# Semaphore accounting for the block-inverse reload in the delta-rule phase, on the Scalar engine's side

A Trainium2 kernel in raw Bass, reviewed for correctness before it was run.

## The reference

~~~python
import numpy as np
import jax
import jax.numpy as jnp
def _softmax(x, axis=-1):
    return jax.nn.softmax(x, axis=axis)
def _gelu(x):
    return jax.nn.gelu(x, approximate=True)
def _silu(x):
    return jax.nn.silu(x)
def _sigmoid(x):
    return jax.nn.sigmoid(x)
def _layernorm(x, axis=-1, eps=1e-05):
    m = jnp.mean(x, axis=axis, keepdims=True)
    v = jnp.var(x, axis=axis, keepdims=True)
    return (x - m) / jnp.sqrt(v + eps)
def _scatter_add(tgt, idx, src, axis=0):
    return tgt.at[idx].add(src)
def _segment_sum(src, seg, n):
    return jax.ops.segment_sum(src, seg, n)
kernel_name = 'mk_seq_postln_d1_jaxref_r4_0bc02e'
def setup_inputs(seed: int=0):
    np.random.seed(seed)
    _w = jnp.asarray
    def _L0_attn_setup():
        import jax, jax.numpy as jnp
        import numpy as np
        B, T, D = (2, 512, 256)
        H, Kd = (16, 64)
        KS = 4
        PROJ = H * Kd
        def _causal_dwconv(x, w, b):
            C = x.shape[-1]
            y = jax.lax.conv_general_dilated(x.transpose(0, 2, 1), w, window_strides=(1,), padding=[(w.shape[-1] - 1, 0)], feature_group_count=C)
            return y.transpose(0, 2, 1) + b
        def _gated_delta_rule(q, k, v, g, beta):
            b, t, h, kd = q.shape
            S0 = jnp.zeros((b, h, kd, kd), q.dtype)
            def step(S, inp):
                q_t, k_t, v_t, g_t, b_t = inp
                Sk = jnp.einsum('bhkv,bhk->bhv', S, k_t)
                delta = jnp.einsum('bhv,bhk->bhkv', v_t, k_t) - jnp.einsum('bhv,bhk->bhkv', Sk, k_t)
                S = jnp.exp(g_t)[..., None, None] * S + b_t[..., None, None] * delta
                o_t = jnp.einsum('bhkv,bhk->bhv', S, q_t)
                return (S, o_t)
            xs = (q.transpose(1, 0, 2, 3), k.transpose(1, 0, 2, 3), v.transpose(1, 0, 2, 3), g.transpose(1, 0, 2), beta.transpose(1, 0, 2))
            _, o = jax.lax.scan(step, S0, xs)
            return o.transpose(1, 0, 2, 3)
        key = jax.random.key(seed)
        ks = jax.random.split(key, 12)
        s = 0.02
        inp = {'x': jax.random.normal(ks[0], (B, T, D), jnp.float32), 'Wq': jax.random.normal(ks[1], (PROJ, D), jnp.float32) * s, 'Wk': jax.random.normal(ks[2], (PROJ, D), jnp.float32) * s, 'Wv': jax.random.normal(ks[3], (PROJ, D), jnp.float32) * s, 'Wo': jax.random.normal(ks[4], (D, PROJ), jnp.float32) * s, 'Wg': jax.random.normal(ks[5], (H, D), jnp.float32) * s, 'Wb': jax.random.normal(ks[6], (H, D), jnp.float32) * s, 'cq_w': jax.random.normal(ks[7], (PROJ, 1, KS), jnp.float32) * s, 'cq_b': jnp.zeros((PROJ,), jnp.float32), 'ck_w': jax.random.normal(ks[8], (PROJ, 1, KS), jnp.float32) * s, 'ck_b': jnp.zeros((PROJ,), jnp.float32), 'cv_w': jax.random.normal(ks[9], (PROJ, 1, KS), jnp.float32) * s, 'cv_b': jnp.zeros((PROJ,), jnp.float32)}
        return inp
    _L0_attn_in = _L0_attn_setup()
    def _L0_ffn_setup():
        import jax, jax.numpy as jnp
        import numpy as np
        E = 64
        K = 6
        CAP = 128
        ROUTE_SCALE = 1.0
        key = jax.random.key(seed)
        ks = jax.random.split(key, 9)
        B, S, D, I = (2, 256, 256, 176)
        SI = 2 * I
        s = 0.02
        return {'x': jax.random.normal(ks[0], (B, S, D), jnp.float32), 'gate_w': jax.random.normal(ks[1], (E, D), jnp.float32) * s, 'gate_b': jnp.zeros((E,), jnp.float32), 'w1': jax.random.normal(ks[2], (E, I, D), jnp.float32) * s, 'w2': jax.random.normal(ks[3], (E, D, I), jnp.float32) * s, 'w3': jax.random.normal(ks[4], (E, I, D), jnp.float32) * s, 'ws1': jax.random.normal(ks[5], (SI, D), jnp.float32) * s, 'ws2': jax.random.normal(ks[6], (D, SI), jnp.float32) * s, 'ws3': jax.random.normal(ks[7], (SI, D), jnp.float32) * s}
    _L0_ffn_in = _L0_ffn_setup()
    _d = {'L0_attn_x': _L0_attn_in['x'], 'L0_attn_Wq': _L0_attn_in['Wq'], 'L0_attn_Wk': _L0_attn_in['Wk'], 'L0_attn_Wv': _L0_attn_in['Wv'], 'L0_attn_Wo': _L0_attn_in['Wo'], 'L0_attn_Wg': _L0_attn_in['Wg'], 'L0_attn_Wb': _L0_attn_in['Wb'], 'L0_attn_cq_w': _L0_attn_in['cq_w'], 'L0_attn_cq_b': _L0_attn_in['cq_b'], 'L0_attn_ck_w': _L0_attn_in['ck_w'], 'L0_attn_ck_b': _L0_attn_in['ck_b'], 'L0_attn_cv_w': _L0_attn_in['cv_w'], 'L0_attn_cv_b': _L0_attn_in['cv_b'], 'L0_ffn_gate_w': _L0_ffn_in['gate_w'], 'L0_ffn_gate_b': _L0_ffn_in['gate_b'], 'L0_ffn_w1': _L0_ffn_in['w1'], 'L0_ffn_w2': _L0_ffn_in['w2'], 'L0_ffn_w3': _L0_ffn_in['w3'], 'L0_ffn_ws1': _L0_ffn_in['ws1'], 'L0_ffn_ws2': _L0_ffn_in['ws2'], 'L0_ffn_ws3': _L0_ffn_in['ws3']}
    _x0 = _d['L0_attn_x']
    _d['L0_attn_x'] = jax.random.normal(jax.random.fold_in(jax.random.key(seed), 1), (2, 2048, 256), dtype=_x0.dtype)
    del _x0
    return _d
def reference(L0_attn_x, L0_attn_Wq, L0_attn_Wk, L0_attn_Wv, L0_attn_Wo, L0_attn_Wg, L0_attn_Wb, L0_attn_cq_w, L0_attn_cq_b, L0_attn_ck_w, L0_attn_ck_b, L0_attn_cv_w, L0_attn_cv_b, L0_ffn_gate_w, L0_ffn_gate_b, L0_ffn_w1, L0_ffn_w2, L0_ffn_w3, L0_ffn_ws1, L0_ffn_ws2, L0_ffn_ws3):
    def _L0_attn_ref(x, Wq, Wk, Wv, Wo, Wg, Wb, cq_w, cq_b, ck_w, ck_b, cv_w, cv_b):
        import jax, jax.numpy as jnp
        import numpy as np
        B, T, D = (2, 512, 256)
        H, Kd = (16, 64)
        KS = 4
        PROJ = H * Kd
        def _causal_dwconv(x, w, b):
            C = x.shape[-1]
            y = jax.lax.conv_general_dilated(x.transpose(0, 2, 1), w, window_strides=(1,), padding=[(w.shape[-1] - 1, 0)], feature_group_count=C)
            return y.transpose(0, 2, 1) + b
        def _gated_delta_rule(q, k, v, g, beta):
            b, t, h, kd = q.shape
            S0 = jnp.zeros((b, h, kd, kd), q.dtype)
            def step(S, inp):
                q_t, k_t, v_t, g_t, b_t = inp
                Sk = jnp.einsum('bhkv,bhk->bhv', S, k_t)
                delta = jnp.einsum('bhv,bhk->bhkv', v_t, k_t) - jnp.einsum('bhv,bhk->bhkv', Sk, k_t)
                S = jnp.exp(g_t)[..., None, None] * S + b_t[..., None, None] * delta
                o_t = jnp.einsum('bhkv,bhk->bhv', S, q_t)
                return (S, o_t)
            xs = (q.transpose(1, 0, 2, 3), k.transpose(1, 0, 2, 3), v.transpose(1, 0, 2, 3), g.transpose(1, 0, 2), beta.transpose(1, 0, 2))
            _, o = jax.lax.scan(step, S0, xs)
            return o.transpose(1, 0, 2, 3)
        b, t, d = x.shape
        q = x @ Wq.T
        k = x @ Wk.T
        v = x @ Wv.T
        q = _causal_dwconv(q, cq_w, cq_b)
        k = _causal_dwconv(k, ck_w, ck_b)
        v = _causal_dwconv(v, cv_w, cv_b)
        g = jax.nn.log_sigmoid(x @ Wg.T)
        beta = jax.nn.sigmoid(x @ Wb.T)
        q = q.reshape(b, t, H, Kd)
        k = k.reshape(b, t, H, Kd)
        v = v.reshape(b, t, H, Kd)
        k = k / jnp.clip(jnp.linalg.norm(k, axis=-1, keepdims=True), 1e-12, None)
        q = q * Kd ** (-0.5)
        o = _gated_delta_rule(q, k, v, g, beta)
        o = o.reshape(b, t, H * Kd)
        return o @ Wo.T
    def _L0_ffn_ref(x, gate_w, gate_b, w1, w2, w3, ws1, ws2, ws3):
        import jax, jax.numpy as jnp
        import numpy as np
        E = 64
        K = 6
        CAP = 128
        ROUTE_SCALE = 1.0
        shape = x.shape
        D = shape[-1]
        xf = x.reshape(-1, D)
        T = xf.shape[0]
        scores = jax.nn.softmax(xf @ gate_w.T, axis=-1)
        _, idx = jax.lax.top_k(scores + gate_b, K)
        weights = jnp.take_along_axis(scores, idx, axis=1) * ROUTE_SCALE
        flat_e = idx.reshape(-1)
        order = jnp.argsort(flat_e)
        se = flat_e[order]
        counts = jnp.bincount(flat_e, length=E)
        starts = jnp.cumsum(counts) - counts
        pos = jnp.arange(T * K) - starts[se]
        tok = order // K
        xb = jnp.zeros((E, CAP, D), xf.dtype).at[se, pos].set(xf[tok], mode='drop')
        h = jax.nn.silu(jnp.einsum('ecd,eid->eci', xb, w1)) * jnp.einsum('ecd,eid->eci', xb, w3)
        yb = jnp.einsum('eci,edi->ecd', h, w2)
        valid = (pos < CAP).astype(xf.dtype)
        contrib = yb[se, jnp.minimum(pos, CAP - 1)]
        wf = weights.reshape(-1)[order] * valid
        y = jnp.zeros_like(xf).at[tok].add(contrib * wf[:, None])
        z = jax.nn.silu(xf @ ws1.T) * (xf @ ws3.T) @ ws2.T
        return (y + z).reshape(shape)
    x = L0_attn_x
    x = _layernorm(x + _L0_attn_ref(x, L0_attn_Wq, L0_attn_Wk, L0_attn_Wv, L0_attn_Wo, L0_attn_Wg, L0_attn_Wb, L0_attn_cq_w, L0_attn_cq_b, L0_attn_ck_w, L0_attn_ck_b, L0_attn_cv_w, L0_attn_cv_b), axis=-1)
    x = _layernorm(x + _L0_ffn_ref(x, L0_ffn_gate_w, L0_ffn_gate_b, L0_ffn_w1, L0_ffn_w2, L0_ffn_w3, L0_ffn_ws1, L0_ffn_ws2, L0_ffn_ws3), axis=-1)
    return x
_drawn_inputs = setup_inputs
def setup_inputs(seed=0):
    import zlib
    import numpy as np
    out = dict(_drawn_inputs(seed))
    spreads = {'L0_attn_cq_b': (0.0, 0.8),
     'L0_attn_ck_b': (0.0, 0.8),
     'L0_attn_cv_b': (0.0, 0.8),
     'L0_ffn_gate_b': (0.0, 0.8)}
    factors = {'L0_attn_Wq': 8.0,
     'L0_attn_Wk': 8.0,
     'L0_attn_Wv': 8.0,
     'L0_attn_Wo': 8.0,
     'L0_attn_Wg': 8.0,
     'L0_attn_Wb': 8.0,
     'L0_attn_cq_w': 8.0,
     'L0_attn_ck_w': 8.0,
     'L0_attn_cv_w': 8.0,
     'L0_ffn_gate_w': 8.0,
     'L0_ffn_w1': 8.0,
     'L0_ffn_w2': 8.0,
     'L0_ffn_w3': 8.0,
     'L0_ffn_ws1': 2.889,
     'L0_ffn_ws2': 2.864,
     'L0_ffn_ws3': 2.859}
    for name, (base, spread) in spreads.items():
        noise = np.random.default_rng([zlib.crc32(name.encode()), seed]).standard_normal(out[name].shape)
        drawn = base * np.exp(spread * noise) if base else spread * noise
        out[name] = jnp.asarray(drawn.astype(out[name].dtype))
    for name, factor in factors.items():
        out[name] = (out[name] * factor).astype(out[name].dtype)
    return out
~~~

## The kernel before

This version failed with a semaphore race:

~~~text
SemaphoreRace: Activation (I-23744) waits for semaphore $135 d_xd_in0 >= 32, which can be met by SP (I-495) (incremented it to 16), SP (I-496) (incremented it to 32) and also by SP (I-497) (incremented it to 48), SP (I-498) (incremented it to 64): on hardware the wait may pass after either.
~~~

Parts that the change does not touch are left out, as marked.

~~~python
from contextlib import ExitStack
import concourse.bass as bass
from concourse import mybir
F32 = mybir.dt.float32
I32 = mybir.dt.int32
ALU = mybir.AluOpType
ACT = mybir.ActivationFunctionType
AX = mybir.AxisListType
NB, T, D = 2, 2048, 256
H, HD = 16, 64
NPAIR = H // 2
NTOK = NB * T
NTILE = NTOK // 128
C = 64
TAPS = 4
SPAN = 256
NSPAN = T // SPAN
NM = NSPAN * NPAIR
NG = NM // 2
SUB = 16
LANE = SUB * C + SUB
UNIT = C // SUB * LANE
REGION = 32 * UNIT
WCOLS = 2 * 3 * 128 + C
E, K, CAP, I = 64, 6, 128, 176
SI = 2 * I
NSLOT = E * CAP
EPS = 1e-5
NEG = -1e30
BIG = 3e38
C_ID, C_INCL, C_SUF, C_ONES, C_SAME, C_SWAP, C_OFF, C_EYE, C_STRICT, C_REST, C_END = (
# ... lines 32 to 40 left out
def gates_phase(nc, a, s):
    sem = s.sem
    with ExitStack() as own:
        def sb(name, cols):
            return own.enter_context(nc.sbuf_tensor(f"gates_{name}", [128, cols], F32))
        def bank(name, banks=1):
            return own.enter_context(nc.psum_tensor(f"gates_{name}", [128, 512 * banks], F32))
# ... lines 48 to 52 left out
        ROWS = (128 + NTOK) * D // 128
# ... lines 54 to 165 left out
def delta_phase(nc, a, s):
    sem = s.sem
    with ExitStack() as own:
        def sb(name, cols):
            return own.enter_context(nc.sbuf_tensor(f"delta_{name}", [128, cols], F32))
        def two(name, cols):
            return [sb(f"{name}{i}", cols) for i in range(2)]
        def bank(name, banks=1):
            return own.enter_context(nc.psum_tensor(f"delta_{name}", [128, 512 * banks], F32))
# ... lines 175 to 189 left out
        kb_in, x_out, xt_out, o_out = sem("d_kb_in"), both("x_out"), both("xt_out"), both("o_out")
        xd_in, xdt_in = both("xd_in"), both("xdt_in")
        proj_k, proj_v, proj_q = sem("d_proj_k"), sem("d_proj_v"), sem("d_proj_q")
        turned, prods, ks, qs, tr, ds, pu = (sem(f"d_{n}") for n in ("turned", "prods", "ks", "qs", "tr", "ds", "pu"))
# ... lines 194 to 206 left out
        QUADS = [(b, h) for b in range(NB) for h in range(2)]
        SLOTS = NM + 7
# ... lines 209 to 221 left out
        def _(sp):
# ... lines 223 to 255 left out
            def store_inverse(group):
                if group >= 2:
                    sp.wait_ge(xd_in[0], 64 * (group - 1))
                    sp.wait_ge(xd_in[1], 64 * (group - 1))
                sp.wait_ge(subst, 30 * (group + 1))
                sp.dma_start(bass.AP(s.x_scratch[group % 2], 0, [[LANE, 128], [C, SUB], [1, SUB]]),
                             view(xi, 0, (SUB, SUB), (1, SUB))).then_inc(x_out[group % 2], 16)
            def load_inverse(m):
# ... lines 264 to 272 left out
                for sh in range(2):
                    sp.dma_start(view(xd[e], 0, (C, 8), (1, C), parts=half(sh)),
                                 bass.AP(s.x_scratch[group % 2], (e * 16 + sh * 8) * UNIT,
                                         [[C, C], [UNIT, 8], [1, C]])).then_inc(xd_in[e], 16)
                    sp.dma_start(view(xd[e], 1024, (C, 4), (1, C), parts=half(sh ^ 1)),
                                 bass.AP(s.x_scratch[group % 2], (e * 16 + sh * 8 + 4) * UNIT,
                                         [[C, C], [UNIT, 4], [1, C]])).then_inc(xd_in[e], 16)
            def store_o(group):
                src, at = o[group % 2], first_pair(group) * 128 * NTOK + group * 2 // NPAIR * SPAN
# ... lines 282 to 312 left out
        def _(pe):
# ... lines 314 to 386 left out
            def inverse_rx(m):
                pe.wait_ge(rt_out, m + 1)
                pe.wait_ge(xd_in[m % 2], 64 * (m // 2 + 1))
                for c in range(4):
                    for b, h in QUADS:
# ... lines 392 to 476 left out
                if is_macro(m):
                    project(m, 0, proj_k)
                if one:
                    chain_solve(*one)
                if is_macro(before):
                    turn_keys(before)
                    turn_values(before, (0, 1))
                if one:
                    chain_update(*one)
                if is_macro(before):
                    exponents(before)
                if is_macro(before):
                    turn_values(before, (2, 3))
                if is_macro(mi):
                    inverse_r(mi)
                if two_:
                    chain_state(*two_)
                if is_macro(m):
                    project(m, 1, proj_v)
                if two_:
                    chain_solve(*two_)
                if is_macro(mi):
                    inverse_rx(mi)
                if two_:
                    chain_update(*two_)
                if is_macro(m):
                    project(m, 2, proj_q)
                if is_macro(mi):
                    inverse_ry1(mi)
                if is_macro(before):
                    products(before)
                if is_macro(mi):
                    inverse_ry2(mi)
        @block.vector
        def _(ve):
            def conv(m, i, tapped, done, taps=(2, 1, 0)):
                e = m % 2
                out = view(kq[e], i * 512, (256, 2), (1, 256))
                for tap in taps:
                    if tap == 2:
                        ve.wait_ge(tapped, m + 1)
                        ve.wait_ge(carried, m + 1)
                    else:
                        ve.wait_ge(done, 3 * m + 2 - tap)
                    column = (m % NPAIR * 3 + i) * (TAPS + 1) + tap
                    ve.scalar_tensor_tensor(out, view(hist[e], i * 2 * 518 + tap, (259, 2), (1, 256)),
                                            cw[:, column:column + 1], out, ALU.mult, ALU.add).then_inc(done, 1)
            def conv_values(m):
                e = m % 2
                out = view(yv[e], 0, (256, 2), (1, 256))
                for tap in (2, 1):
                    if tap == 2:
                        ve.wait_ge(tap_v, m + 1)
                        ve.wait_ge(carried, m + 1)
                    else:
                        ve.wait_ge(conv_v, 2 * m + 1)
                    column = (m % NPAIR * 3 + 2) * (TAPS + 1) + tap
                    ve.scalar_tensor_tensor(out, view(hist[e], 518 + tap, (259, 2), (1, 256)),
                                            cw[:, column:column + 1], out, ALU.mult, ALU.add).then_inc(conv_v, 1)
            def gate(m):
                e = m % 2
                ve.wait_ge(eg_in[e], 32 * (m // 2 + 1))
                ve.wait_ge(conv_k, 3 * m + 3)
                ve.wait_ge(conv_q, 3 * m + 3)
                if m >= 8:
                    ve.wait_ge(ds, (m // 2 - 3) * 4)
                ve.tensor_tensor(view(kqg, ring(m), (512, 2), (C, 8), (1, C)), view(kq[e], 0, (512, 2), (C, 8), (1, C)),
                                 view(eg[e], 0, (1, 2), (C + 1, 8), (1, C)), ALU.mult).then_inc(gated, 1)
            def lengths(m):
                ve.wait_ge(squared, m + 1)
                if m >= 1:
                    ve.wait_ge(small, m)
                ve.tensor_reduce(n2[:, :], view(sq, 0, (C, 8), (1, C)), AX.X, ALU.add).then_inc(norms, 1)
            def inverse_lengths(m):
                ve.wait_ge(clipped, m + 1)
                ve.reciprocal(rn[:, :], n2[:, :]).then_inc(recip, 1)
            def mask(m):
                e = m % 2
                ve.wait_ge(prods, m + 1)
                ve.wait_ge(weighted, m + 1)
                if m >= 8:
                    ve.wait_ge(pu, (m // 2 - 3) * 4)
                ve.tensor_tensor(view(kkq, ring(m), (C, 8), (512, 2), (1, C)), view(p_xy, 0, (128, 8), (C, 2), (1, C)),
                                 view(ex[e], 0, (C + 1, 8), (1, 2), (1, C)), ALU.mult).then_inc(masked, 1)
            def substitute(group, rows):
                for row in rows:
                    i, left, at = row + 1, SUB - 1 - row, group * 30 + row * 2
                    if row == 0:
                        ve.wait_ge(kb_in, 16 * (group + 1))
                        ve.wait_ge(xi_set, group + 1)
                    else:
                        ve.wait_ge(subst, at)
                    ve.tensor_tensor(view(outer, 0, (left, i), (1, left)), view(xi, row, (SUB, i), (0, left)),
                                     view(kb, row * SUB + row + 1, (0, i), (1, left)), ALU.mult).then_inc(subst, 1)
                    ve.wait_ge(subst, at + 1)
                    ve.tensor_tensor(view(xi, row + 1, (SUB, i), (1, left)), view(xi, row + 1, (SUB, i), (1, left)),
                                     view(outer, 0, (left, i), (1, left)), ALU.subtract).then_inc(subst, 1)
            def horner(m, product, first, done, flipped=False):
                dims = (C, 4), (1, C - first)
                ve.wait_ge(product, m + 1)
                ve.tensor_tensor(view(kkq, ring(m) + first, (256, 2), *dims),
                                 view(xd[m % 2], first, (1024 if flipped else 256, 2), *dims),
                                 view(p_i, first, (512, 2), *dims), ALU.subtract).then_inc(done, 1)
            def residual(group, c):
                n = group * 4 + c
                ve.wait_ge(ks, n + 1)
                if c == 0:
                    ve.wait_ge(vp_out, 8 * (group * 2 + 2))
                ve.tensor_tensor(view(r, 0, (128, 2), (C, 2), (1, C)),
                                 view(kpv, ring(group * 2) + 512 + c * C, (256, 2), (1024, 2), (1, C)),
                                 view(p_c, 0, (512, 2), (C, 2), (1, C)), ALU.subtract).then_inc(r_out, 1)
            def update(group, c):
                n = group * 4 + c
                ve.wait_ge(pu, n + 1)
                ve.wait_ge(sd_out, n + 1)
                ve.tensor_tensor(view(state, first_pair(group) * 128, (C, 2), (128, 2), (1, C)),
                                 view(sd, 0, (128, 2), (C, 2), (1, C)),
                                 view(p_c, 256, (512, 2), (C, 2), (1, C)), ALU.add).then_inc(s_out, 1)
            for t in range(SLOTS):
                m, before, mi = t, t - 1, inverse_macro(t)
                one, two_ = chain_step(t, 0), chain_step(t, 1)
                subst_group = (t - 3) // 2
                odd, even = t % 2 == 1 and 0 <= subst_group < NG, t % 2 == 0 and 0 <= subst_group < NG
                if is_macro(mi - 1):
                    horner(mi - 1, ry2_done, 32, tt_out)
                if one:
                    residual(*one)
                if is_macro(before):
                    conv(before, 1, tap_q, conv_q)
                    gate(before)
                if even:
                    substitute(subst_group, range(6, 9))
                if one:
                    update(*one)
                if is_macro(m):
                    conv(m, 0, tap_k, conv_k, (2,))
                if two_:
                    residual(*two_)
                if is_macro(m):
                    conv(m, 0, tap_k, conv_k, (1, 0))
                if even:
                    substitute(subst_group, range(9, 11))
                if odd:
                    substitute(subst_group, range(0, 2))
                if is_macro(before):
                    lengths(before)
                if even:
                    substitute(subst_group, range(11, SUB - 1))
                if odd:
                    substitute(subst_group, range(2, 6))
                if is_macro(before):
                    inverse_lengths(before)
                if is_macro(mi):
                    horner(mi, rx_done, 16, y1_out)
                if two_:
                    update(*two_)
                if is_macro(m):
                    conv_values(m)
                if is_macro(mi):
                    horner(mi, ry1_done, 32, y2_out, flipped=True)
                if is_macro(before):
                    mask(before)
        @block.scalar
        def _(ac):
            def history(m, n, projected):
                e = m % 2
                ac.wait_ge(projected, m + 1)
                if n == 0 and m >= 2:
                    ac.wait_ge(conv_k, 3 * (m - 1))
                    ac.wait_ge(saved, m - 1)
                if n == 1 and m >= 2:
                    ac.wait_ge(turned, m - 1)
                if n == 2 and m >= 2:
                    ac.wait_ge(conv_q, 3 * (m - 1))
                ac.activation(view(hist[e], n * 518 + 3, (259, 2), (1, 256)), view(p_j, 512 if n == 2 else 0, (1, 512)), ACT.Copy)
            def last_tap(m, i, out, done):
                e, column = m % 2, (m % NPAIR * 3 + i) * (TAPS + 1)
                if m >= 2:
                    ac.wait_ge(prods, m - 1)
                    ac.wait_ge(gated, m - 1)
                ac.activation(out, view(p_j, 512 if i == 1 else 0, (1, 512)), ACT.Identity, bias=cw[:, column + 4:column + 5],
                              scale=cw[:, column + 3:column + 4]).then_inc(done, 1)
            def decay(m):
                e = m % 2
                ac.wait_ge(arg, m + 1)
                if m >= 2:
                    ac.wait_ge(masked, m - 1)
                ac.activation(view(ex[e], 1, (C + 1, 8), (1, C)), view(p_j, 512, (C, 8), (1, C)), ACT.Exp).then_inc(exped, 1)
            def keys_values(m):
                ac.wait_ge(turned, m + 1)
                if m >= 1:
                    ac.wait_ge(norms, m)
                ac.activation(view(sq, 0, (256, 2), (1, 256)), view(p_xy, 0, (512, 2), (1, 256)), ACT.Square).then_inc(squared, 1)
                if m >= 8:
                    ac.wait_ge(ds, (m // 2 - 3) * 4)
                ac.activation(view(kpv, ring(m), (256, 2), (512, 2), (1, 256)),
                              view(p_xy, 0, (512, 2), (256, 2), (1, 256)), ACT.Copy).then_inc(kv_out, 1)
            def turned_r(m):
                ac.wait_ge(rt_done, m + 1)
                ac.activation(view(rt, 0, (C, 12), (1, 48)), view(p_i, 0, (C, 12), (1, 48)), ACT.Copy).then_inc(rt_out, 1)
                ac.wait_ge(xd_in[m % 2], 32 * (m // 2 + 1))
                ac.activation(view(kkq, ring(m), (C, 8), (1, SUB)), view(xd[m % 2], 0, (C, 8), (1, SUB)),
                              ACT.Copy).then_inc(first_out, 1)
            def solved(group, c):
                ac.wait_ge(tr, group * 4 + c + 1)
                ac.activation(view(u, 0, (128, 2), (1, 128)), view(p_c, 128, (512, 2), (1, 128)), ACT.Copy).then_inc(u_out, 1)
            def turn_inverse(group):
                ac.wait_ge(subst, 30 * (group + 1))
                if group >= 1:
                    ac.wait_ge(xt_out[(group - 1) % 2], 16 * ((group - 1) // 2 + 1))
                ac.activation(view(xit, 0, (SUB, SUB), (1, SUB)), view(xi, 0, (1, SUB), (SUB, SUB)), ACT.Copy).then_inc(xit_out, 1)
            def store_turned(group):
                if group >= 2:
                    ac.wait_ge(xdt_in[0], 32 * (group - 1))
                    ac.wait_ge(xdt_in[1], 32 * (group - 1))
                ac.wait_ge(xit_out, group + 1)
                ac.dma_start(bass.AP(s.x_scratch[group % 2], REGION, [[LANE, 128], [C, SUB], [1, SUB]]),
                             view(xit, 0, (SUB, SUB), (1, SUB))).then_inc(xt_out[group % 2], 16)
            def scale_keys(m):
                ac.wait_ge(clipped_bp, 2 * m + 2)
                ac.wait_ge(kv_out, m + 1)
                for g in range(8):
                    at = ring(m) + g * C
                    ac.activation(kpv[:, at:at + C], kpv[:, at:at + C], ACT.Copy, scale=fk[:, g:g + 1]).then_inc(kp_out, 1)
            def scale_values(m, units):
                ac.wait_ge(small, m + 1)
                for g in units:
                    at = ring(m) + 512 + g * C
                    ac.activation(kpv[:, at:at + C], kpv[:, at:at + C], ACT.Copy, scale=root[:, g:g + 1]).then_inc(vp_out, 1)
            def output(group, c):
                ac.wait_ge(pu, 4 * group + c + 1)
                if c == 0 and group >= 2:
                    ac.wait_ge(o_out[group % 2], 48 * (group // 2))
                ac.activation(view(o[group % 2], c * C, (512, 2), (256, 2), (1, C)), view(p_c, 384, (512, 2), (C, 2), (1, C)),
                              ACT.Copy, scale=HD ** -0.5).then_inc(o_done, 1)
            def store_kk(m):
                group = m // 2
                ac.wait_ge(masked, m + 1)
                if group >= 2:
                    ac.wait_ge(kb_in, 16 * (group - 1))
                for sh in range(2):
                    ac.dma_start(bass.AP(s.n_scratch[group % 2], (m % 2 * 16 + sh * 8) * UNIT, [[C, C], [UNIT, 8], [1, C]]),
                                 view(kkq, ring(m), (C, 8), (1, C), parts=half(sh))).then_inc(kk_out[group % 2], 16)
            for t in range(SLOTS):
                m, before, mi = t, t - 1, inverse_macro(t)
                one, two_ = chain_step(t, 0), chain_step(t, 1)
                if is_macro(t - 2):
                    store_kk(t - 2)
                if is_macro(m):
                    history(m, 0, proj_k)
                if one:
                    solved(*one)
                if is_macro(m):
                    last_tap(m, 0, kq[m % 2][:, 0:512], tap_k)
                if is_macro(t - 2):
                    scale_values(t - 2, range(0, 4))
                if one:
                    output(*one)
                if is_macro(before):
                    decay(before)
                if is_macro(before):
                    keys_values(before)
                if is_macro(mi):
                    turned_r(mi)
                if is_macro(t - 2):
                    scale_values(t - 2, range(4, 8))
                if is_macro(m):
                    history(m, 1, proj_v)
                if two_:
                    solved(*two_)
                if is_macro(m):
                    last_tap(m, 2, yv[m % 2][:, :], tap_v)
                if t % 2 == 0 and 0 <= (t - 4) // 2 < NG:
                    turn_inverse((t - 4) // 2)
                    store_turned((t - 4) // 2)
                if two_:
                    output(*two_)
                if is_macro(m):
                    history(m, 2, proj_q)
                    last_tap(m, 1, kq[m % 2][:, 512:1024], tap_q)
                if is_macro(before):
                    scale_keys(before)
        @block.gpsimd
        def _(po):
            def carry_in(m):
                e = m % 2
                if m >= 2:
                    po.wait_ge(conv_q, 3 * (m - 1))
                    po.wait_ge(turned, m - 1)
                if m >= NPAIR:
                    po.wait_ge(saved, m - NPAIR + 1)
                po.tensor_copy(view(hist[e], 0, (259, 6), (1, 3)),
                               view(carry, m % NPAIR * 18, (3, 6), (1, 3))).then_inc(carried, 1)
            def carry_out(m):
                po.wait_ge(tap_q, m + 1)
                po.wait_ge(tap_v, m + 1)
                po.wait_ge(carried, m + 1)
                po.tensor_copy(view(carry, m % NPAIR * 18, (3, 6), (1, 3)),
                               view(hist[m % 2], 256, (259, 6), (1, 3))).then_inc(saved, 1)
            def off_diagonal(m):
                po.wait_ge(masked, m + 1)
                if m >= 1:
                    po.wait_ge(rt_done, m)
                po.tensor_tensor(view(noff, SUB, (C, 8), (1, 48)), view(kkq, ring(m) + SUB, (C, 8), (1, 48)),
                                 view(const, C_OFF + SUB, (0, 8), (1, 48)), ALU.mult).then_inc(noff_out, 1)
            def clip(m):
                po.wait_ge(norms, m + 1)
                po.tensor_scalar(n2[:, :], n2[:, :], 1e-24, None, ALU.max).then_inc(clipped, 1)
            def factors(m):
                po.wait_ge(recip, m + 1)
                if m >= 1:
                    po.wait_ge(kp_out, 8 * m)
                po.tensor_tensor(bp[:, :], s.beta[:, m * 8:m * 8 + 8], rn[:, :], ALU.mult).then_inc(clipped_bp, 1)
                po.tensor_tensor(fk[:, :], s.kd[:, m * 8:m * 8 + 8], rn[:, :], ALU.mult).then_inc(clipped_bp, 1)
            def weight(m):
                e = m % 2
                po.wait_ge(exped, m + 1)
                po.wait_ge(clipped_bp, 2 * m + 1)
                po.tensor_tensor(view(ex[e], 1, (C + 1, 8), (1, C)), view(ex[e], 1, (C + 1, 8), (1, C)),
                                 view(bp, 0, (1, 8), (0, C)), ALU.mult).then_inc(weighted, 1)
            def roots(m):
                if m >= 1:
                    po.wait_ge(vp_out, 8 * m)
                po.tensor_tensor(root[:, :], n2[:, :], view(s.half_power, 0, (0, 8)), ALU.pow).then_inc(small, 1)
            def decay_state(group, c):
                n = group * 4 + c
                if n >= 1:
                    po.wait_ge(s_out, n)
                po.tensor_tensor(view(sd, 0, (128, 2), (C, 2), (1, C)),
                                 view(state, first_pair(group) * 128, (C, 2), (128, 2), (1, C)),
                                 view(s.eg_end, group * 16 + c, (4, 2), (8, 2), (0, C)), ALU.mult).then_inc(sd_out, 1)
            for t in range(SLOTS):
                m, before, mi = t, t - 1, inverse_macro(t)
                one, two_ = chain_step(t, 0), chain_step(t, 1)
                if one:
                    decay_state(*one)
                if is_macro(mi):
                    off_diagonal(mi)
                if is_macro(m):
                    carry_in(m)
                if is_macro(before):
                    carry_out(before)
                if t % 2 and 0 <= (t - 3) // 2 < NG:
                    group = (t - 3) // 2
                    if group >= 1:
                        po.wait_ge(x_out[(group - 1) % 2], 16 * ((group - 1) // 2 + 1))
                        po.wait_ge(xit_out, group)
                    po.tensor_copy(xi[:, :], const[:, C_EYE:C_EYE + SUB * SUB]).then_inc(xi_set, 1)
                if two_:
                    decay_state(*two_)
                if is_macro(before):
                    clip(before)
                    factors(before)
                    weight(before)
                    roots(before)
def expert_weights(sp, a, s, e):
    at = e % s.ahead
    sp.dma_start(s.w13[:, at * 704:at * 704 + 704], a["w13"][e, :, :]).then_inc(s.weights_in[at], 16)
    sp.dma_start(s.w2[0:88, at * 512:at * 512 + 512], a["w2"][e, :, :]).then_inc(s.weights_in[at], 16)
def mix_phase(nc, a, s):
    sem = s.sem
    with ExitStack() as own:
        def sb(name, cols, dt=F32):
            return own.enter_context(nc.sbuf_tensor(f"mix_{name}", [128, cols], dt))
        def some(n, name, cols, dt=F32):
            return [sb(f"{name}{i}", cols, dt) for i in range(n)]
        def bank(name):
            return own.enter_context(nc.psum_tensor(f"mix_{name}", [128, 512], F32))
        SP3 = 3 * 128
        wo, gw, gb, ebase = sb("wo", NPAIR * D), sb("gw", 2 * E), sb("gb", E), sb("ebase", E)
        ws1, ws3, ws2 = sb("ws1", 2 * SP3), sb("ws3", 2 * SP3), sb("ws2", 3 * D)
        tokens = sb("tokens", NTILE, I32)
        ot, xr, y1, x1t, xz = some(2, "ot", 2048), some(2, "xr", D), some(2, "y1", D), some(2, "x1t", D), some(2, "xz", D)
        x1 = some(4, "x1", D + E)
        st, mv, rstd, shift = sb("st", 6), sb("mv", 2), sb("rstd", 1), sb("shift", 1)
        negmax, expsum, rsum, es = sb("negmax", 1), sb("expsum", 1), sb("rsum", 1), sb("es", E)
        biased, rep, m8, m6, mask = sb("biased", E + 2), sb("rep", E + 2), sb("m8", 8), sb("m6", 8), some(2, "mask", E)
        keep, val, v8, slot = sb("keep", E), sb("val", E), sb("v8", 8), some(2, "slot", 8, I32)
        gate, ht = sb("gate", SP3), sb("ht", SP3)
        p_y = [bank("p_y0"), bank("p_y1")]
        p_t, p_g, p_c, p_h1, p_h3, p_z = (bank(n) for n in ("p_t", "p_g", "p_c", "p_h1", "p_h3", "p_z"))
        wo_in, weights_in, preset = sem("m_wo_in"), sem("m_weights_in"), sem("m_preset")
        ot_in, xr_in = [sem(f"m_ot_in{i}") for i in range(2)], [sem(f"m_xr_in{i}") for i in range(2)]
        x1_stored, xz_stored = [sem(f"m_x1_stored{i}") for i in range(4)], [sem(f"m_xz_stored{i}") for i in range(2)]
        y_done, logits, counts, rest, up1, up3, down, x1tr = (
            sem(f"m_{n}") for n in ("y_done", "logits", "counts", "rest", "up1", "up3", "down", "x1tr"))
        y1_out, st_out, mv_out, negmax_out, rsum_out, score_out, biased_out, m8_out, m6_out, rep_out, mask_out = (
            sem(f"m_{n}") for n in ("y1_out", "st_out", "mv_out", "negmax_out", "rsum_out", "score_out", "biased_out",
                                    "m8_out", "m6_out", "rep_out", "mask_out"))
        silu, h_out, keep_out, back, val_out, v8_out, slot_out, xz_out = (
            sem(f"m_{n}") for n in ("silu", "h_out", "keep_out", "back", "val_out", "v8_out", "slot_out", "xz_out"))
        escore, tanh, x1_out, x1t_out = (sem(f"m_{n}") for n in ("escore", "tanh", "x1_out", "x1t_out"))
        eps, power, shifted = sem("m_eps"), sem("m_power"), sem("m_shifted")
        scattered = [sem(f"m_scattered{i}") for i in range(2)]
        ident = s.const[:, C_ID:C_ID + 128]
        SLOTS = NTILE + 3
        WEIGHTS = 8
        def is_tile(i):
            return 0 <= i < NTILE
        block = own.enter_context(nc.Block())
        @block.sync
# ... lines 878 to 1130 left out
def expert_phase(nc, a, s):
    sem = s.sem
    with ExitStack() as own:
        def sb(name, cols, dt=F32):
            return own.enter_context(nc.sbuf_tensor(f"expert_{name}", [128, cols], dt))
        def some(n, name, cols):
            return [sb(f"{name}{i}", cols) for i in range(n)]
        def banks(name):
            return [own.enter_context(nc.psum_tensor(f"expert_{name}{i}", [128, 512], F32)) for i in range(2)]
# ... lines 1140 to 1147 left out
        HALF = I // 2
# ... lines 1149 to 1255 left out
def combine_phase(nc, a, s, out):
    sem = s.sem
    with ExitStack() as own:
        def two(name, cols):
            return [own.enter_context(nc.sbuf_tensor(f"combine_{name}{i}", [128, cols], F32)) for i in range(2)]
# ... lines 1261 to 1265 left out
        GROUPS = NTILE // 4
# ... lines 1267 to 1323 left out
def program(nc, a, out):
    with ExitStack() as ctx:
        s = Memory()
        def sb(name, cols, dt=F32):
            return ctx.enter_context(nc.sbuf_tensor(name, [128, cols], dt))
        def dram(name, shape, dt=F32):
            return nc.dram_tensor(name, shape, dt, kind="Internal")
        s.sem = lambda name: nc.alloc_semaphore(name=name)
# ... lines 1332 to 1341 left out
        with nc.cleanup_on_exit(), ExitStack() as attention:
            def asb(name, cols):
                return attention.enter_context(nc.sbuf_tensor(name, [128, cols], F32))
# ... lines 1345 to 1385 left out
def kernel(**inputs):
# ... lines 1387 to 1429 left out
    a = {n: nc.dram_tensor(f"in_{n}", v.shape, mybir.dt.from_np(v.dtype), kind="ExternalInput").ap()
         for n, v in arrays.items()}
    out = nc.dram_tensor("out", (NTOK, D), F32, kind="ExternalOutput")
# ... lines 1433 to 1436 left out
~~~

## The change

Each macro inverts its 64×64 triangular blocks from 16×16 diagonal inverses. These go through a DRAM scratch and come back into `xd` as the natural layout, plus a half-swapped copy of units 4 to 7 at column 1024. The reload is four DMAs on `xd_in[e]`, 64 counts per macro of that parity. The change makes `turned_r` on the Scalar engine wait for the whole reload before it copies the first block column into `kkq`, as the Tensor engine already does.

~~~diff
--- before.py
+++ after.py
@@ -673,9 +673,9 @@
                               view(p_xy, 0, (512, 2), (256, 2), (1, 256)), ACT.Copy).then_inc(kv_out, 1)
             def turned_r(m):
                 ac.wait_ge(rt_done, m + 1)
                 ac.activation(view(rt, 0, (C, 12), (1, 48)), view(p_i, 0, (C, 12), (1, 48)), ACT.Copy).then_inc(rt_out, 1)
-                ac.wait_ge(xd_in[m % 2], 32 * (m // 2 + 1))
+                ac.wait_ge(xd_in[m % 2], 64 * (m // 2 + 1))
                 ac.activation(view(kkq, ring(m), (C, 8), (1, SUB)), view(xd[m % 2], 0, (C, 8), (1, SUB)),
                               ACT.Copy).then_inc(first_out, 1)
             def solved(group, c):
                 ac.wait_ge(tr, group * 4 + c + 1)
~~~

## The check

The check is the build for the chip, then a run in the instruction-level simulator with its race detector on. The run must end, and the outputs must be finite and agree with the reference within bounds. The ways it can end:

A. it passes
B. a data race: two accesses to the same memory (SBUF, PSUM or DRAM) that nothing orders, a PSUM bank conflict among them
C. a semaphore race: a wait that different increments can meet, or an increment or clear that is not ordered with a wait and can change what the wait sees
D. deadlock or hang: instructions wait on each other for ever, whether the build finds the cycle, the simulator stops, or the run times out
E. NaN or inf turns up in an output or on the way
F. wrong values: finite, but they differ from the reference by more than the check allows
G. a read of memory that was never written or still holds another tile's data, or an access out of bounds
H. the build refuses the kernel: no space, an operand or instruction that the hardware rules do not allow, or a check of the builder such as low-precision accumulation
I. the chip stops the program with an error

## The review, before the run

**The wait that changed.** `load_inverse(m)` issues two DMAs for each `sh` in `range(2)`, each with `.then_inc(xd_in[e], 16)`. One macro therefore adds 64 to `xd_in[m % 2]`. Macros 0, 2, 4 bring `xd_in[0]` to 64, 128, 192, and `64 * (m // 2 + 1)` gives the same numbers. Odd macros match on `xd_in[1]`.

The old 32 could be met by any two of four unordered DMAs. Even in issue order, the first two are both `sh = 0`, so the `sh = 1` half of `xd` could still be stale. The new value requires all four.

**Other visible users of `xd_in`.**
- `inverse_rx` waits `64 * (m // 2 + 1)`: same count.
- `store_inverse` waits `64 * (group - 1)` on both parities. Groups 0 to group-2 give group-1 loads per parity, so it matches.
- `horner` has no `xd_in` wait. It waits on `rx_done`, `ry1_done` or `ry2_done`, all behind the Tensor engine's full wait.

**Can the next load help meet this wait?** The load for m+2 raises the same semaphore. If it were in flight beside the load for m, three old completions and one new one would make 64. It also overwrites `xd[e]`, so SP needs a wait on the readers of macro m. That wait is in the left-out lines 264 to 272. The Tensor engine's 64 wait already needs the same ordering. A wait on `tt_out` would supply it, since `tt_out` follows `ry2_done`, which follows the Tensor engine's wait.

**Write-after-read on `xd`.** `turned_r` reads `xd` and raises `first_out` after `rt_out`. `inverse_rx` needs only `rt_out`, so `tt_out` alone need not cover this read. SP has to be ordered behind this read, for example through a wait on `first_out`. That ordering is not shown, and the change does not alter the need for it.

**`kkq` columns 0 to 15.** `store_kk` reads them by DMA before `turned_r` overwrites them. The visible links are `kb_in` before `substitute`, `subst` before `store_inverse`, and the reload before this wait. The `kk_out` and `x_out` waits on SP are left out. With the full count the Scalar engine inherits the whole chain. `off_diagonal` reads only from column 16.

**Deadlock.** The four DMAs are issued back to back with no wait between them, so asking for 64 instead of 32 needs no extra progress from any engine. The Tensor engine already asks for it. `rt_out` is raised before the wait, so `inverse_rx` is not held by it.

**`xdt_in`.** `store_turned` waits `32 * (group - 1)`, which fits two DMAs per load. The issuing lines are hidden. Only `xd` visibly has a swapped copy.

**Bounds.** The swapped read starts at `(e * 16 + sh * 8 + 4) * UNIT` and takes four units. Its last unit is 31 of the 32 in `REGION`. A diagonal block ends at 3120 + 15·64 + 15 = 4095, inside a `UNIT` of 4160. The destination ends at column 1280. The width of `xd` is hidden, but the earlier version built and these DMAs ran.

**Numerics of the swapped layout.** The visible parts agree. `rt` holds 12 units, enough for eight natural and four swapped. The `ry1` step uses `flipped=True` and subtracts from the copy at 1024. The steps before and after subtract from the natural copy. Columns from 16 are settled by the first step and those from 32 by the later ones, which fits four nilpotent 16-blocks.

The earlier run stopped at the first macro, so this arithmetic and the later buffer reuse were not shown to work. The Tensor engine's operand choices are hidden.

**Least trust.** The hidden SP waits in `load_inverse` that guard reuse of `xd[e]`, and the hidden half selection in `inverse_ry1` and `inverse_ry2`. No visible line contradicts either.

Chances: A 0.69, B 0.09, C 0.07, D 0.02, E 0.02, F 0.08, G 0.02, H 0.005, I 0.005.

Forecast: A.

## The result

The version failed with a data race.

~~~text
PsumBankConflict: PSUM bank conflict (core 0): DVE READ(delta_p_c) and the earlier Activation READ(delta_p_c) both use PSUM bank 6, partitions 0-31, and nothing orders them: the earlier instruction is Activation instruction #183 and engine DVE is only synchronized with Activation instructions through #177. Two engines may not access one 2048-byte PSUM bank within the same 32-partition quadrant at the same time, reads included and whether or not their bytes overlap (here partitions 0-127 on Activation and 0-127 on DVE): the bank is one single-ported RAM per partition and the hardware does not arbitrate. On trn2 the NEFF runs to completion and NRT reports TRAINIUM_NC_ERROR_TYPE_PSUM_COLLISION (NRT_EXEC_COMPLETED_WITH_ERR, code 1004), a colliding read can return corrupted data and a colliding Activation or DVE write is mostly dropped; measured for every pairing of a PE write, an Activation read or write and a DVE read or write in one block, clean across quadrants and across banks. Order the two with a semaphore wait, or put them on different banks. (neuron-cc's scheduler fences such pairs, in a pass concourse does not run; Tile serializes the accesses to each PSUM bank.)
Prior Instruction I-23850 : ACT Activation wait:S[d_pu]>=1 out=[dt.float32@delta_o0_set:[[1024, 128], [256, 4], [1, 64]]] in=[dt.float32@delta_p_c_set+384:[[1024, 128], [512, 2], [1, 128]], 0, 0.125, 0] func=ActivationFunctionType.Copy  update:S[d_o_done]++1
Current Instruction I-18778 : DVE TensorTensor wait:S[d_sd_out]>=1 out=[dt.float32@state_set:[[1024, 128], [64, 2], [128, 2], [1, 64]]] in=[dt.float32@delta_sd_set:[[256, 128], [1, 256]], dt.float32@delta_p_c_set+256:[[1024, 128], [512, 2], [1, 128]]] op=AluOpType.add  update:S[d_s_out]++1
~~~

## The repair

A later version passed the same check. Against the failing version:

~~~diff
--- before.py
+++ after.py
@@ -444,19 +444,19 @@
                             mm = pe.matmul(view(p_c, b * 512 + 128 + q * C, (1, C), parts=half(sh)),
                                            view(kkq, ring(group * 2 + q) + b * 256 + c * C, (1, C), parts=half(sh)),
                                            view(r, (b * 2 + q) * C, (1, C), parts=half(sh)),
                                            start=False, stop=False, skip_group_check=True)
                 mm.then_inc(tr, 1)
             def chain_update(group, c):
                 n = group * 4 + c
                 pe.wait_ge(u_out, n + 1)
                 if c == 0:
-                    pe.wait_ge(kp_out, 8 * (group * 2 + 2))
+                    pe.wait_ge(kp_out, group * 2 + 2)
                 for q in range(2):
                     for b, h in QUADS:
                         mm = pe.matmul(view(p_c, b * 512 + 256 + q * C, (1, C), parts=half(h)),
                                        view(kpv, ring(group * 2 + q) + b * 256 + c * C, (1, C), parts=half(h ^ b)),
                                        view(u, (b * 2 + q) * C, (1, C), parts=half(h ^ b)),
                                        start=False, stop=False, skip_group_check=True)
                 mm.then_inc(ds, 1)
                 if c == 0:
                     pe.wait_ge(masked, group * 2 + 2)
@@ -481,22 +481,22 @@
                 if is_macro(before):
                     turn_keys(before)
                     turn_values(before, (0, 1))
                 if one:
                     chain_update(*one)
                 if is_macro(before):
                     exponents(before)
                 if is_macro(before):
                     turn_values(before, (2, 3))
+                if two_:
+                    chain_state(*two_)
                 if is_macro(mi):
                     inverse_r(mi)
-                if two_:
-                    chain_state(*two_)
                 if is_macro(m):
                     project(m, 1, proj_v)
                 if two_:
                     chain_solve(*two_)
                 if is_macro(mi):
                     inverse_rx(mi)
                 if two_:
                     chain_update(*two_)
                 if is_macro(m):
@@ -581,19 +581,20 @@
                 n = group * 4 + c
                 ve.wait_ge(ks, n + 1)
                 if c == 0:
                     ve.wait_ge(vp_out, 8 * (group * 2 + 2))
                 ve.tensor_tensor(view(r, 0, (128, 2), (C, 2), (1, C)),
                                  view(kpv, ring(group * 2) + 512 + c * C, (256, 2), (1024, 2), (1, C)),
                                  view(p_c, 0, (512, 2), (C, 2), (1, C)), ALU.subtract).then_inc(r_out, 1)
             def update(group, c):
                 n = group * 4 + c
-                ve.wait_ge(pu, n + 1)
+                ve.wait_ge(ds, n + 1)
+                ve.wait_ge(o_done, n + 1)
                 ve.wait_ge(sd_out, n + 1)
                 ve.tensor_tensor(view(state, first_pair(group) * 128, (C, 2), (128, 2), (1, C)),
                                  view(sd, 0, (128, 2), (C, 2), (1, C)),
                                  view(p_c, 256, (512, 2), (C, 2), (1, C)), ALU.add).then_inc(s_out, 1)
             for t in range(SLOTS):
                 m, before, mi = t, t - 1, inverse_macro(t)
                 one, two_ = chain_step(t, 0), chain_step(t, 1)
                 subst_group = (t - 3) // 2
                 odd, even = t % 2 == 1 and 0 <= subst_group < NG, t % 2 == 0 and 0 <= subst_group < NG
@@ -604,30 +605,32 @@
                 if is_macro(before):
                     conv(before, 1, tap_q, conv_q)
                     gate(before)
                 if even:
                     substitute(subst_group, range(6, 9))
                 if one:
                     update(*one)
                 if is_macro(m):
                     conv(m, 0, tap_k, conv_k, (2,))
+                if even:
+                    substitute(subst_group, range(9, 12))
                 if two_:
                     residual(*two_)
                 if is_macro(m):
                     conv(m, 0, tap_k, conv_k, (1, 0))
-                if even:
-                    substitute(subst_group, range(9, 11))
                 if odd:
                     substitute(subst_group, range(0, 2))
+                if even:
+                    substitute(subst_group, range(12, 13))
                 if is_macro(before):
                     lengths(before)
                 if even:
-                    substitute(subst_group, range(11, SUB - 1))
+                    substitute(subst_group, range(13, SUB - 1))
                 if odd:
                     substitute(subst_group, range(2, 6))
                 if is_macro(before):
                     inverse_lengths(before)
                 if is_macro(mi):
                     horner(mi, rx_done, 16, y1_out)
                 if two_:
                     update(*two_)
                 if is_macro(m):
@@ -686,24 +689,18 @@
                     ac.wait_ge(xt_out[(group - 1) % 2], 16 * ((group - 1) // 2 + 1))
                 ac.activation(view(xit, 0, (SUB, SUB), (1, SUB)), view(xi, 0, (1, SUB), (SUB, SUB)), ACT.Copy).then_inc(xit_out, 1)
             def store_turned(group):
                 if group >= 2:
                     ac.wait_ge(xdt_in[0], 32 * (group - 1))
                     ac.wait_ge(xdt_in[1], 32 * (group - 1))
                 ac.wait_ge(xit_out, group + 1)
                 ac.dma_start(bass.AP(s.x_scratch[group % 2], REGION, [[LANE, 128], [C, SUB], [1, SUB]]),
                              view(xit, 0, (SUB, SUB), (1, SUB))).then_inc(xt_out[group % 2], 16)
-            def scale_keys(m):
-                ac.wait_ge(clipped_bp, 2 * m + 2)
-                ac.wait_ge(kv_out, m + 1)
-                for g in range(8):
-                    at = ring(m) + g * C
-                    ac.activation(kpv[:, at:at + C], kpv[:, at:at + C], ACT.Copy, scale=fk[:, g:g + 1]).then_inc(kp_out, 1)
             def scale_values(m, units):
                 ac.wait_ge(small, m + 1)
                 for g in units:
                     at = ring(m) + 512 + g * C
                     ac.activation(kpv[:, at:at + C], kpv[:, at:at + C], ACT.Copy, scale=root[:, g:g + 1]).then_inc(vp_out, 1)
             def output(group, c):
                 ac.wait_ge(pu, 4 * group + c + 1)
                 if c == 0 and group >= 2:
                     ac.wait_ge(o_out[group % 2], 48 * (group // 2))
@@ -722,46 +719,44 @@
                 one, two_ = chain_step(t, 0), chain_step(t, 1)
                 if is_macro(t - 2):
                     store_kk(t - 2)
                 if is_macro(m):
                     history(m, 0, proj_k)
                 if one:
                     solved(*one)
                 if is_macro(m):
                     last_tap(m, 0, kq[m % 2][:, 0:512], tap_k)
-                if is_macro(t - 2):
-                    scale_values(t - 2, range(0, 4))
                 if one:
                     output(*one)
                 if is_macro(before):
                     decay(before)
                 if is_macro(before):
                     keys_values(before)
                 if is_macro(mi):
                     turned_r(mi)
                 if is_macro(t - 2):
-                    scale_values(t - 2, range(4, 8))
+                    scale_values(t - 2, range(0, 4))
                 if is_macro(m):
                     history(m, 1, proj_v)
                 if two_:
                     solved(*two_)
                 if is_macro(m):
                     last_tap(m, 2, yv[m % 2][:, :], tap_v)
+                if two_:
+                    output(*two_)
                 if t % 2 == 0 and 0 <= (t - 4) // 2 < NG:
                     turn_inverse((t - 4) // 2)
                     store_turned((t - 4) // 2)
-                if two_:
-                    output(*two_)
+                if is_macro(t - 2):
+                    scale_values(t - 2, range(4, 8))
                 if is_macro(m):
                     history(m, 2, proj_q)
                     last_tap(m, 1, kq[m % 2][:, 512:1024], tap_q)
-                if is_macro(before):
-                    scale_keys(before)
         @block.gpsimd
         def _(po):
             def carry_in(m):
                 e = m % 2
                 if m >= 2:
                     po.wait_ge(conv_q, 3 * (m - 1))
                     po.wait_ge(turned, m - 1)
                 if m >= NPAIR:
                     po.wait_ge(saved, m - NPAIR + 1)
@@ -779,62 +774,69 @@
                     po.wait_ge(rt_done, m)
                 po.tensor_tensor(view(noff, SUB, (C, 8), (1, 48)), view(kkq, ring(m) + SUB, (C, 8), (1, 48)),
                                  view(const, C_OFF + SUB, (0, 8), (1, 48)), ALU.mult).then_inc(noff_out, 1)
             def clip(m):
                 po.wait_ge(norms, m + 1)
                 po.tensor_scalar(n2[:, :], n2[:, :], 1e-24, None, ALU.max).then_inc(clipped, 1)
             def factors(m):
                 po.wait_ge(recip, m + 1)
                 if m >= 1:
-                    po.wait_ge(kp_out, 8 * m)
+                    po.wait_ge(kp_out, m)
                 po.tensor_tensor(bp[:, :], s.beta[:, m * 8:m * 8 + 8], rn[:, :], ALU.mult).then_inc(clipped_bp, 1)
                 po.tensor_tensor(fk[:, :], s.kd[:, m * 8:m * 8 + 8], rn[:, :], ALU.mult).then_inc(clipped_bp, 1)
             def weight(m):
                 e = m % 2
                 po.wait_ge(exped, m + 1)
                 po.wait_ge(clipped_bp, 2 * m + 1)
                 po.tensor_tensor(view(ex[e], 1, (C + 1, 8), (1, C)), view(ex[e], 1, (C + 1, 8), (1, C)),
                                  view(bp, 0, (1, 8), (0, C)), ALU.mult).then_inc(weighted, 1)
+            def scale_keys(m):
+                po.wait_ge(kv_out, m + 1)
+                po.wait_ge(clipped_bp, 2 * m + 2)
+                po.tensor_tensor(view(kpv, ring(m), (C, 8), (1, C)), view(kpv, ring(m), (C, 8), (1, C)),
+                                 view(fk, 0, (1, 8), (0, C)), ALU.mult).then_inc(kp_out, 1)
             def roots(m):
                 if m >= 1:
                     po.wait_ge(vp_out, 8 * m)
                 po.tensor_tensor(root[:, :], n2[:, :], view(s.half_power, 0, (0, 8)), ALU.pow).then_inc(small, 1)
             def decay_state(group, c):
                 n = group * 4 + c
                 if n >= 1:
                     po.wait_ge(s_out, n)
                 po.tensor_tensor(view(sd, 0, (128, 2), (C, 2), (1, C)),
                                  view(state, first_pair(group) * 128, (C, 2), (128, 2), (1, C)),
                                  view(s.eg_end, group * 16 + c, (4, 2), (8, 2), (0, C)), ALU.mult).then_inc(sd_out, 1)
             for t in range(SLOTS):
                 m, before, mi = t, t - 1, inverse_macro(t)
                 one, two_ = chain_step(t, 0), chain_step(t, 1)
                 if one:
                     decay_state(*one)
                 if is_macro(mi):
                     off_diagonal(mi)
+                if is_macro(t - 2):
+                    scale_keys(t - 2)
+                    roots(t - 2)
                 if is_macro(m):
                     carry_in(m)
                 if is_macro(before):
                     carry_out(before)
                 if t % 2 and 0 <= (t - 3) // 2 < NG:
                     group = (t - 3) // 2
                     if group >= 1:
                         po.wait_ge(x_out[(group - 1) % 2], 16 * ((group - 1) // 2 + 1))
                         po.wait_ge(xit_out, group)
                     po.tensor_copy(xi[:, :], const[:, C_EYE:C_EYE + SUB * SUB]).then_inc(xi_set, 1)
                 if two_:
                     decay_state(*two_)
                 if is_macro(before):
                     clip(before)
                     factors(before)
                     weight(before)
-                    roots(before)
 def expert_weights(sp, a, s, e):
     at = e % s.ahead
     sp.dma_start(s.w13[:, at * 704:at * 704 + 704], a["w13"][e, :, :]).then_inc(s.weights_in[at], 16)
     sp.dma_start(s.w2[0:88, at * 512:at * 512 + 512], a["w2"][e, :, :]).then_inc(s.weights_in[at], 16)
 def mix_phase(nc, a, s):
     sem = s.sem
     with ExitStack() as own:
         def sb(name, cols, dt=F32):
             return own.enter_context(nc.sbuf_tensor(f"mix_{name}", [128, cols], dt))
~~~

## Which parts matter

Each of these was run through the same check:

- only the part of the repair at lines 590 to 621 (from `ve.wait_ge(pu, n + 1)`) of the failing version: failed with a data race ("RaceCondition: Single-core race (core 0) / WRITE(delta_outer) without proper synchronization with prior op READ(delta_outer) which is DVE instruction #85, but this WRITE is only synchronized with DVE instructions through #84. / Prior Instruction I-18605 : DVE TensorTensor wait:S[d_subst]>=25 out=[dt.float32@delta_xi_set+13:[[256, 128], [16, 13], [1, 3]]] in=[dt.float32@delta_xi_set+13:[[256, 128], [16, 13], [1, 3]], dt.float32@delta_outer_set:[[64, 128], [1, 39]]] op=AluOpType.subtract  update:S[d_subst]++1")
- only the part of the repair at lines 742 to 749 (from `scale_values(t - 2, range(4, 8))`) of the failing version: failed with a data race ("RaceCondition: Single-core race (core 0) / READ(delta_kpv) without proper synchronization with prior op WRITE(delta_kpv) which is Activation instruction #35, but this READ is only synchronized with Activation instructions through #22. / Prior Instruction I-23580 : ACT Activation wait:S[d_small]>=1 out=[dt.float32@delta_kpv_set+512:[[8192, 128], [1, 64]]] in=[dt.float32@delta_kpv_set+512:[[8192, 128], [1, 64]], 0, dt.float32@delta_root_set:[[8, 128], [1, 1]], 0] func=ActivationFunctionType.Copy  update:S[d_vp_out]++1")
- only the part of the repair at lines 752 to 788 (from `if two_:`) of the failing version: failed with a data race ("RaceCondition: Single-core race (core 0) / READ(delta_kpv) without proper synchronization with prior op WRITE(delta_kpv) which is Activation instruction #34, but this READ is only synchronized with Activation instructions through #26. / Prior Instruction I-23581 : ACT Activation wait:S[d_small]>=1 out=[dt.float32@delta_kpv_set+768:[[8192, 128], [1, 64]]] in=[dt.float32@delta_kpv_set+768:[[8192, 128], [1, 64]], 0, dt.float32@delta_root_set+4:[[8, 128], [1, 1]], 0] func=ActivationFunctionType.Copy  update:S[d_vp_out]++1")
- only the part of the repair at lines 797 to 831 (from `def roots(m):`) of the failing version: failed with a data race ("RaceCondition: Single-core race (core 0) / READ(delta_kpv) without proper synchronization with prior op WRITE(delta_kpv) which is Pool instruction #22, but this READ is only synchronized with Pool instructions through #20. / Prior Instruction I-27800 :  PL TensorTensor wait:S[d_factors]>=2 out=[dt.float32@delta_kpv_set:[[8192, 128], [1, 512]]] in=[dt.float32@delta_kpv_set:[[8192, 128], [1, 512]], dt.float32@delta_fk_set:[[8, 128], [1, 8], [0, 64]]] op=AluOpType.mult  update:S[d_kp_out]++1")
- the repair without its part at lines 453 to 493 (from `pe.wait_ge(kp_out, 8 * (group * 2 + 2))`) of the failing version: deadlocked ("DeadlockException: Deadlock detected! / simulate(): machine quiescent with 40 timeline(s) still parked — deadlock: /   core 0 I-18778: parked on SemWait { wait: SyncWait { sync_type: semaphore, id: 147, ant_name: Some("d_ds"), wait_mode: sem_ge_imm, wait_value: Some(1), wait_reg: None }, receive_overhead_ns: 11 }")
- the repair without its part at lines 590 to 621 (from `ve.wait_ge(pu, n + 1)`) of the failing version: deadlocked ("DeadlockException: Deadlock detected! / simulate(): machine quiescent with 11 timeline(s) still parked — deadlock: /   core 0 I-18602: parked on SemWait { wait: SyncWait { sync_type: semaphore, id: 173, ant_name: Some("d_subst"), wait_mode: sem_ge_imm, wait_value: Some(26), wait_reg: None }, receive_overhead_ns: 7 }")

## Why

**The fault.** In each chain step the DVE and the Activation engine both read `p_c`, and one increment releases both. `update` waits with `ve.wait_ge(pu, n + 1)` and `ve.wait_ge(sd_out, n + 1)`. It then reads `view(p_c, 256, (512, 2), ...)`. `output` waits with `ac.wait_ge(pu, 4 * group + c + 1)`, the same count, and reads `view(p_c, 384, (512, 2), ...)`.

`p_c` is 1024 fp32 per partition, which is two banks. The DVE reads columns 256–383 and 768–895. Activation reads 384–511 and 896–1023. The bytes are disjoint, but both banks and all partitions are shared.

**How the message arises.** Both instructions are those of n = 0: Activation shows `S[d_pu]>=1` and the DVE shows `S[d_sd_out]>=1`. The newest Activation instruction that the DVE is ordered behind here fits a path through the Tensor engine. `chain_update` waits on `u_out`, which `solved` raises.

The numbers fit the first step of a slot. With `solved` as #177, the Activation loop next issues `last_tap` (#178), four `scale_values` (#179–182) and `output` (#183). The tool says the DVE is synchronized through #177 and the conflict is with #183.

The `xd_in` change is sound and stays in the passing version. The conflict was already in the version before, whose run stopped earlier on the semaphore race.

**What removes it.** `ve.wait_ge(o_done, n + 1)` in `update`. `output` raises `o_done` once per step, so the DVE read now follows the Activation read. This is a real ordering and not only a way to quiet the check. Replacing `pu` by `ds` adds no safety: `o_done` for step n already implies `pu` for step n, because `output` waits on it.

**The runs of parts.** None isolates this line, because the cuts split edits that belong together.
- Only lines 590 to 621 holds the new waits, but leaves `range(11, SUB - 1)` after the new `range(9, 12)` and `range(12, 13)`. Rows 11 and 12 run twice. The prior instruction waits on 25, which is group 0, row 12. The repeated row 11 waits only on 22, hence the `delta_outer` race.
- Without lines 590 to 621 the DVE has `range(9, 11)` and then `range(13, SUB - 1)`. Rows 11 and 12 are missing, `subst` stops at 22, and row 13 waits for 26. That deadlock says nothing about `o_done`.
- Without lines 453 to 493 the Tensor engine still waits for `8 * (group * 2 + 2)` = 16 on `kp_out`, now raised once per macro. `ds` is not raised, and `update` parks on `d_ds` >= 1.
- Lines 742 to 749 alone scale units 0–3 twice. Lines 752 to 788 alone scale units 4–7 twice. Lines 797 to 831 alone scale the keys on Pool as well as on Activation. Each ends in a `delta_kpv` race of its own.

**What is apart from the fault.** Moving `scale_keys` to Pool, with its `kp_out` counts, moving `roots`, re-splitting the `substitute` rows, and moving `chain_state` and `scale_values` do not order the two reads. Moving `output(*two_)` earlier changes when `o_done` comes, not whether the wait is there.

**Not settled.** The smallest repair would be the `o_done` wait alone: not run. In the lines shown, `output` has no wait on the same step's `update`, so no cycle is visible. Much of the Tensor engine's code is left out, and another conflict could lie behind this one.

## On a chip

It would do harm on a chip whenever the two reads overlap in time. The Trainium skill's page on PSUM says that a ScalarE read and a VectorE read of one bank and quadrant collide even on disjoint columns, that the run ends with status 1004, and that colliding reads mostly return wrong data. Here that data goes into `state` and the output; how often the two overlap in this kernel is not shown.

## The review in hindsight

The review traced the `xd_in` counts correctly and found the changed wait sound, as the passing version confirms. The step that went wrong was leaving the rest of the phase unexamined. It noted that "The earlier run stopped at the first macro, so this arithmetic and the later buffer reuse were not shown to work", yet kept to the buffers, waits and reads tied to the reload.

No PSUM bank was examined at all. The assumption was that code outside the change had no fault of its own, although the earlier failure had kept the chain steps from being checked.

Both accesses were visible. Listing the readers of `p_c` gives `residual` and `update` on the DVE, and `solved` and `output` on Activation. `update` and `output` both wait on `pu` at n + 1, neither waits on the other, and their offsets 256 and 384 with a step of 512 fall in the same two banks. `o_done` is raised by `output`, and no DVE line waits on it. That pair alone speaks against A and points to B, which was given 0.09.

## What to carry to other kernels

When a change clears an early failure, review everything that the stopped run never reached, not only the changed line. For each PSUM bank list every engine that reads or writes it, and look for two engines released by the same semaphore count: a common release orders neither against the other. Two reads by different engines of disjoint columns in one bank and quadrant still need an order between them.
